# A change to a kernel

A Trainium2 kernel in raw Bass. Each change is traced through the code before it is run; then its result is given, and at the end why.

## The inputs

The reference program's inputs, by name, type and shape:

~~~text
x: float32 [16, 512, 256]
ctx_1024: float32 [16, 1601, 256]
mask_BxS2_bk0: bool [16, 1601]
L0_xattn_Wq: float32 [256, 256]
L0_xattn_Wkv: float32 [256, 512]
L0_xattn_Wp: float32 [256, 256]
L0_xattn_bp: float32 [256]
L0_xattn_ln_g: float32 [16]
L0_xattn_ln_b: float32 [16]
L0_ffn_U1: float32 [256, 64]
L0_ffn_V1: float32 [64, 1024]
L0_ffn_b1: float32 [1024]
L0_ffn_U2: float32 [1024, 64]
L0_ffn_V2: float32 [64, 256]
L0_ffn_b2: float32 [256]
L1_xattn_Wq: float32 [256, 16]
L1_xattn_bq: float32 [16]
L1_xattn_Wk: float32 [256, 16]
L1_xattn_bk: float32 [16]
L1_xattn_Wv: float32 [256, 16]
L1_xattn_bv: float32 [16]
L1_xattn_Wout: float32 [256, 256]
L1_xattn_bout: float32 [256]
L1_ffn_phi: float32 [256, 64, 32]
L1_ffn_W: float32 [64, 256, 256]
L1_ffn_b: float32 [64, 256]
~~~

## The kernel

This version passes the check below. Parts that the changes do not touch are left out, as marked.

~~~python
from contextlib import ExitStack
import concourse.bass as bass
from concourse import mybir
ALU = mybir.AluOpType
ACT = mybir.ActivationFunctionType
AX = mybir.AxisListType
F32 = mybir.dt.float32
BF16 = mybir.dt.bfloat16
I32 = mybir.dt.int32
P = 128
B, S, D = 16, 512, 256
NK = 1601
QT = S // P
KC = -(-NK // P)
KL = NK - (KC - 1) * P
H, HD = 16, 16
HG = 4
G = H // HG
NP = 6 * HD
NR = NP + 3
# ... lines 21 to 23 left out
A1 = 16
NS, SP_, NE = 2048, 32, 64
# ... lines 26 to 30 left out
STEPS = G * KC
GELU_C = 0.7978845608028654
GELU_A = 0.044715
def key_rows(c):
    return P if c < KC - 1 else KL
# ... lines 36 to 46 left out
    at = []
# ... lines 48 to 50 left out
    for i, label in enumerate(HEAD_BANK):
        head[label] = i * HEAD_PACE
    head["X", 4, 0] += 2.0
    for label, pos in head.items():
# ... lines 55 to 63 left out
    for label, pos in head.items():
# ... lines 65 to 144 left out
    for pos, _, of, label in sorted(at):
# ... lines 146 to 149 left out
SIGNALS = {
    "T": ("h_full", "h_free"), "K": ("h_full", "h_free"), "Q": ("h_full", "h_free"), "kv1": ("h_full", "h_free"),
    "X": ("h_full", "h_free", "pl_ready"), "ssq": ("ssq_done",), "kn": ("kn_ready",),
    "ln0v": ("ln0_var",), "ln0a": ("xn0_ready",),
    "attnT": ("t_mm", "t_act"), "proj": ("t_mm",), "v2": ("t_mm",), "xT": ("t_mm", "t_act"), "u1": ("t_mm", "t_act"),
    "V1": ("t_mm", "t_act"), "gpre": ("g_pre",), "gtanh": ("g_tanh",), "gpost": ("g_post",), "U2": ("t_mm",),
# ... lines 156 to 162 stand in the diff
    name = label[0]
    if name == "ld":
        return [(f"cin_loaded{label[1] % 2}", 16)]
# ... lines 166 to 174 left out
    value, at = {}, {}
    for it in range(-2, B + 1):
# ... lines 177 to 196 left out
def at(name, b, *label):
    return AT[(name, b) + label]
# ... lines 199 to 208 left out
def ring_uses():
# ... lines 210 to 221 left out
    last = {2: None, 3: None, 7: None}
    ring, homes, back = {}, [], {}
# ... lines 224 to 232 left out
        last[home] = i
        ring[use] = i
    return ring, homes, [(u, k) for u, k in order]
RING, HOMES, RING_ORDER = ring_uses()
def lent_until(b):
    return max(i for i, (_, k) in enumerate(RING_ORDER) if HOMES[i][0] == 7 and k < STEPS * (b + 1) + 38)
def layers(nc, x, ctx_in, mask, w, x3_d, xn_d, xnT_d, y_d, out):
    with ExitStack() as keep:
# ... lines 241 to 257 stand in the diff
        bank = [psum[:, i, :] for i in range(8)]
        S_BANK, V_BANK, H_BANK, T_BANK = (0, 1), 4, 5, (6, 7)
        k_d = nc.dram_tensor("k_planes", (B, 2, P, 3, NK), BF16, kind="Internal").ap()
# ... lines 261 to 263 left out
        wq = sb("wq", [P, 2, D])
        wkv = sb("wkv", [P, 2, 2 * D])
# ... lines 266 to 273 left out
        bq = sb("bq", [A1, 1])
        bkv = sb("bkv", [P, 1])
        sel = sb("sel", [P, P])
        wst = sb("wst", [P, D + 1])
# ... lines 278 to 280 left out
        gcol = sb("gcol", [P, 1])
        bcol = sb("bcol", [P, 1])
        mean_w = sb("mean_w", [P, 4, H])
        maskb = sb("maskb", [P, KC, B])
        cin = sb("cin", [P, 2, 4, D])
        cT = sb("cT", [P, 2, 2, S])
        kraw = sb("kraw", [P, 2, 4, D])
        sq = sb("sq", [P, 4, D])
        ssq = sb("ssq", [P, 4, H])
# ... lines 290 to 294 left out
        xk = sb("xk", [P, 2, S])
# ... lines 296 to 305 stand in the diff
        nr = sb("nr", [HG * QT, P])
        o_sb = sb("o_sb", [P, S])
        rec = sb("rec", [P, QT * HG])
        attn = sb("attn", [P, QT, D])
        xw = sb("xw", [P, QT, D])
        xn = sb("xn", [P, QT, D])
        xnT = sb("xnT", [P, 2, S])
        bst = sb("bst", [P, QT, 6])
        mv = sb("mv", [P, QT, 2])
        rs = sb("rs", [P, QT])
        pT = sb("pT", [P, S])
        hx = sb("hx", [P, 4, S])
        g_a = sb("g_a", [P, S])
        gt = sb("gt", [P, S])
        kv1T = sb("kv1T", [P, NK])
        kva = sb("kva", [P, KC, 3 * A1])
# ... lines 322 to 324 left out
        qa = sb("qa", [P, QT, P])
        ksum = sb("ksum", [P, 4, 4])
        onec = sb("onec", [A1, 1])
        qvar = sb("qvar", [P, QT])
        sg = sb("sg", [P, QT])
        powers = sb("powers", [P, 3])
        rs3 = sb("rs3", [P, QT])
# ... lines 332 to 337 stand in the diff
        setup_pool = sem("setup_pool")
        setup_pe = sem("setup_pe")
# ... lines 340 to 342 left out
        h_full = sem("h_full")
        h_free = sem("h_free")
        ssq_done = sem("ssq_done")
        kn_ready = sem("kn_ready")
        pl_ready = sem("pl_ready")
# ... lines 348 to 357 left out
        s_full = sem("s_full")
        s_exp = sem("s_exp")
        pv_mm = sem("pv_mm")
# ... lines 361 to 364 left out
        based = sem("based")
        t_mm = sem("t_mm")
        t_act = sem("t_act")
# ... lines 368 to 373 stand in the diff
        g_post = sem("g_post")
# ... lines 375 to 377 left out
        sc_inv = sem("sc_inv")
# ... lines 379 to 384 stand in the diff
                if 0 <= b < B and label[0] in steps:
                    steps[label[0]](b, *label[1:])
        def alone(it, steps):
            for s in range(STEPS):
                for place in range(3):
                    woven_steps(it, steps, s, place)
        block = st.enter_context(nc.Block())
# ... lines 392 to 399 stand in the diff
                (u2[:, :, :], w["L0_ffn_U2"].rearrange("(k p) n -> p k n", p=P)),
# ... lines 401 to 410 left out
            ]
# ... lines 412 to 426 stand in the diff
                prev = {0: (b - 1, 4, 0), 1: (b - 1, 3, 1), 2: (b, 0, 1), 3: (b, 1, 1), 4: (b, 2, 1)}[n]
                if prev[0] >= 0:
                    sp.wait_ge(h_full, at("h_full", prev[0], "T", *prev[1:]))
                if n == 1:
                    sp.dma_start(cin[:, i, :, :], x[b].rearrange("(t p) d -> p t d", p=P)).then_inc(cin_loaded[i], 16)
                elif n == 4:
                    sp.dma_start(cin[0:KL, i, 0, :], ctx_d[b, (KC - 1) * P:NK, :]).then_inc(cin_loaded[i], 16)
# ... lines 434 to 482 left out
            def load_tail(b):
# ... lines 484 to 489 left out
                for r in (0, 64):
                    sp.dma_start(kv1T[r:r + 32, 0:3 * S].rearrange("a (x n) -> a x n", n=P),
                                 kv1_d[b, 0:3].rearrange("i (j a) n -> a (i j) n", j=4)).then_inc(kv1_loaded, 16)
                    sp.dma_start(kv1T[r:r + 32, 3 * S:NK], kv1_d[b, 3][0:32, 0:NK - 3 * S]).then_inc(kv1_loaded, 16)
            def store_tail(b):
                sp.wait_ge(t_dve, at("t_dve", b, "res", 3, QT - 1))
                sp.dma_start(x3_d[b].rearrange("(p t) d -> p t d", t=QT), xw[:, :, :]).then_inc(x_stored, 16)
                sp.wait_ge(xn_ready, at("xn_ready", b, "lna", 3))
                sp.dma_start(xn_d[b].rearrange("(p t) d -> p t d", t=QT), xn[:, :, :]).then_inc(x_stored, 16)
                sp.wait_ge(t_act, at("t_act", b, "xT", 3, 1))
                sp.dma_start(xnT_d[b], xnT[:, :, :]).then_inc(x_stored, 16)
            def load_maxima(n):
                sp.wait_ge(nm_ready, n + 1)
# ... lines 503 to 513 stand in the diff
                for s in range(STEPS):
                    n, c = b * G + s // KC, s % KC
                    if c == MAX_STEP + 1 and n + 1 < B * G:
# ... lines 517 to 524 stand in the diff
            pool.wait_ge(ident_made, 1)
# ... lines 526 to 539 stand in the diff
                ins.then_inc(pool_step, 1)
                pool.wait_ge(pool_step, count[0])
            def first_norm(b):
                pool.wait_ge(ln0_var, at("ln0_var", b, "ln0v"))
                link(pool.tensor_scalar(rs0[:, :], mv0[:, :, 1], EPS, None, ALU.add))
                link(pool.tensor_tensor(rs0[:, :], rs0[:, :], powers[:, 0:1].broadcast_to((P, QT)), ALU.pow))
                for t in range(QT):
                    ins = pool.tensor_scalar(cin[:, 1, t, :], cin[:, 1, t, :], mv0[:, t, 0:1], rs0[:, t:t + 1],
                                             ALU.subtract, ALU.mult)
                ins.then_inc(xn0_ready, 1)
            def scaled(b, n):
# ... lines 551 to 558 left out
                src = kraw[:, n % 2, 0:m, :].rearrange("p c (h d) -> p c h d", h=H)
# ... lines 560 to 569 left out
            def base(b, k):
                if k == 1:
                    pool.wait_ge(xw_loaded, at("xw_loaded", b, "ldX"))
                else:
                    pool.wait_ge(xn_ready, at("xn_ready", b, "lna", k - 1))
                bias = (bpr, b2r, bor)[k - 1]
                pool.tensor_tensor(xw[:, :, :], xw[:, :, :], bias[:, None, :].broadcast_to((P, QT, D)),
                                   ALU.add).then_inc(based, 1)
            def normalised(b, k):
                pool.wait_ge(ln_var, at("ln_var", b, "lnv", k))
# ... lines 580 to 591 stand in the diff
                    pool.wait_ge(h_free, at("h_free", b, "V1", f))
                n = at("g_pre", b, "gpre", f)
                if n >= 3:
                    pool.wait_ge(g_post, n - 2)
                t, h = gts[f % 2][:, :], hx[:, f % 4, :]
                link(pool.tensor_tensor(t, h, h, ALU.mult))
# ... lines 598 to 603 stand in the diff
                pool.tensor_tensor(h, h, t, ALU.add).then_inc(g_post, 1)
            def keys_centred(b):
                pool.wait_ge(kv1_loaded, at("kv1_loaded", b, "ldX"))
                pool.wait_ge(km_ready, at("km_ready", b, "kmr"))
                pool.tensor_scalar(kv1T[:, :], kv1T[:, :], kmean[:, 0:1], None, ALU.subtract).then_inc(kc_ready, 1)
            def score_inverse(b):
                pool.wait_ge(sc_var, at("sc_var", b, "cse"))
                link(pool.tensor_tensor(sg[:, :], qvar[:, :], powers[:, 1:2].broadcast_to((P, QT)), ALU.pow))
                link(pool.tensor_scalar(sg[:, :], sg[:, :], 1e-8, None, ALU.add))
# ... lines 613 to 642 stand in the diff
                    pe.wait_ge(cin_loaded[i], at(f"cin_loaded{i}", b, "ld", n))
# ... lines 644 to 646 left out
                else:
                    for h in range(2):
                        last = tr(hb[:, h * KL:(h + 1) * KL], cin[0:KL, i, 0, h * P:(h + 1) * P], ident[0:KL, 0:KL])
                last.then_inc(h_full, 1)
# ... lines 651 to 662 stand in the diff
                                  start=(k == 0), stop=(k == 1))
# ... lines 664 to 670 stand in the diff
                        last = mm(hb[32 * j:32 * j + 32, 0:w], w1kv[:, k, :], cT[:, n % 2, k, j * P:j * P + w],
# ... lines 672 to 678 stand in the diff
                        last = tr(hb[:, a * P:(a + 1) * P], kraw[:, n % 2, a, h * P:(h + 1) * P], ident[:, :])
# ... lines 680 to 682 left out
                last.then_inc(h_full, 1)
# ... lines 684 to 795 left out
            def keys_mean(b):
# ... lines 797 to 807 left out
            def covariance(b):
# ... lines 809 to 853 left out
            def layer_one_out(b, t):
                if t == 0:
                    pe.wait_ge(t_act, at("t_act", b, "o1"))
                if t >= 2:
                    pe.wait_ge(t_dve, at("t_dve", b, "res", 3, t - 2))
                mm((b6, b7)[t % 2][:, 0:D + 1], pT[:, t * P:(t + 1) * P], wst[:, :], start=True,
                   stop=True).then_inc(t_mm, 1)
            steps = {"T": transpose_in, "K": keys_values, "Q": queries, "kv1": layer_one_keys, "X": transpose_heads,
                     "attnT": heads_transposed, "proj": project, "xT": transpose_x, "u1": ffn_rank, "V1": ffn_up,
# ... lines 863 to 875 stand in the diff
                    n = b * G + g
                    pieces = iter(pieces_of(b * STEPS + s))
# ... lines 878 to 903 left out
            alone(B, steps)
        @block.scalar
        def _(act):
# ... lines 907 to 916 stand in the diff
                    fn(cT[:, 0, :, 0:KL], hb[:, 0:2 * KL].rearrange("p (h k) -> p h k", h=2),
                       ACT.Copy).then_inc(h_free, 1)
# ... lines 919 to 922 left out
            def keys_values(b, c):
# ... lines 924 to 929 stand in the diff
                fn(kraw[0:m, n % 2, a, :], hb[0:m, 0:D], ACT.Copy)
                if a == 0:
                    squares_free(b, n)
# ... lines 933 to 938 stand in the diff
                fn(sq[:, 2 * i:2 * i + 2, :].rearrange("p a d -> p (a d)"), hb, ACT.Square).then_inc(h_free, 1)
# ... lines 940 to 946 stand in the diff
                   accum_out=ksum[0:r, b % 4, i:i + 1]).then_inc(h_free, 1)
            def transposed_heads(b, n, h):
# ... lines 949 to 954 stand in the diff
                fn(xk[:, i, 0:m], hb[:, 0:m], ACT.Identity, bias=bcol[:, 0:1], scale=gcol[:, 0:1])
                fn(pl[:, i, 0, 0:m], hb[:, 0:m], ACT.Identity, bias=bcol[:, 0:1], scale=gcol[:, 0:1]).then_inc(h_free, 1)
            def exponentials(b, g, c, j):
                m, k = key_rows(c), STEPS * b + KC * g + c
                act.wait_ge(s_full, 4 * k + j + 1)
                if j == 0 and k >= 2:
                    act.wait_ge(pv_mm, k - 1)
                fn(probs[0:m, 4 * (k % 2) + j, :], bank[S_BANK[j % 2]][0:m, :], ACT.Exp,
                   scale=float(HD) ** 0.5).then_inc(s_exp, 1)
# ... lines 964 to 976 left out
            def ffn_up(b, f):
                if f < 4:
                    act.wait_ge(t_mm, at("t_mm", b, "V1", f))
                    src, signal = b6, t_act
                else:
                    act.wait_ge(h_full, at("h_full", b, "V1", f))
                    src, signal = hb, h_free
# ... lines 984 to 993 left out
            def layer_one_exp(b, p):
# ... lines 995 to 997 left out
                act.wait_ge(h_full, at("h_full", b, "s1", p))
                fn(hx[0:m, c % 4, :], hb[0:m, :], ACT.Exp, bias=maskb[0:m, c, b:b + 1]).then_inc(h_free, 1)
                if c + 1 < KC:
                    act.wait_ge(t_mm, at("t_mm", b, "s1", p))
                    fn(hx[:, c % 4 + 1, :], b6, ACT.Exp, bias=maskb[:, c + 1, b:b + 1]).then_inc(t_act, 1)
            def layer_one_copied(b):
                act.wait_ge(t_mm, at("t_mm", b, "pv1", 3))
                fn(pT[:, :], b7, ACT.Copy).then_inc(t_act, 1)
            steps = {"T": transposed_in, "K": keys_values, "Q": queries, "kv1": layer_one_keys, "X": transposed_heads,
                     "attnT": lambda b, h: to_xnT(b, h, "attnT", h), "xT": lambda b, k, h: to_xnT(b, h, "xT", k, h),
# ... lines 1008 to 1013 stand in the diff
                    n = b * G + g
# ... lines 1015 to 1026 left out
        def _(dve):
            v = nc.vector
            hb = bank[H_BANK]
            b6, b7 = bank[T_BANK[0]], bank[T_BANK[1]]
            made = [0]
            def setup(ins):
                made[0] += 1
                ins.then_inc(setup_dve, 1)
# ... lines 1035 to 1083 stand in the diff
                ins.then_inc(dve_step, 1)
                dve.wait_ge(dve_step, count[0])
            def first_moments(b):
                dve.wait_ge(cin_loaded[1], at("cin_loaded1", b, "ld", 1))
                for t in range(QT):
                    ins = v.bn_stats(bst0[:, t, :], cin[:, 1, t, :])
                link(ins)
                for t in range(QT):
                    ins = v.bn_aggr(mv0[:, t, :], bst0[:, t, :])
                ins.then_inc(ln0_var, 1)
            def square_sums(b, n):
# ... lines 1095 to 1113 left out
            def maxima_rows(n):
                r = RING["max", n]
                src = bank[HOMES[r][0]][0:HG * QT, 0:P]
# ... lines 1117 to 1136 left out
            def residual(b, k, i):
# ... lines 1138 to 1142 left out
                else:
                    src = (b6, b7)[i % 2]
                    link(v.reciprocal(rs3[:, i:i + 1], src[:, D:D + 1]))
                    v.scalar_tensor_tensor(out=xw[:, i, :], in0=src[:, 0:D], scalar=rs3[:, i:i + 1], in1=xw[:, i, :],
                                           op0=ALU.mult, op1=ALU.add).then_inc(t_dve, 1)
            def row_sums(b, k, t):
                dve.wait_ge(t_dve, at("t_dve", b, "res", k, t if k == 3 else t // 2))
                v.bn_stats(bst[:, t, :], xw[:, t, :]).then_inc(ln_sum, 1)
            def moments(b, k):
                dve.wait_ge(ln_sum, at("ln_sum", b, "bns", k, QT - 1))
# ... lines 1153 to 1158 stand in the diff
                v.tensor_scalar(kmean[:, :], kmean[:, :], 1.0 / NK, None, ALU.mult).then_inc(km_ready, 1)
            def covariance(b):
                dve.wait_ge(t_mm, at("t_mm", b, "cov"))
                v.tensor_scalar(cov[:, :], b6[0:A1, 0:A1], 1.0 / (NK - 1), None, ALU.mult).then_inc(t_dve, 1)
            def covariance_queries(b):
                dve.wait_ge(t_mm, at("t_mm", b, "cq"))
                v.tensor_tensor(cq, b6[0:A1, :], q1T[:, :], ALU.mult).then_inc(t_dve, 1)
# ... lines 1166 to 1168 left out
            def scale_queries(b):
                dve.wait_ge(sc_inv, at("sc_inv", b, "sgp"))
                for r in (0, 64):
                    ins = v.tensor_tensor(qa[:, :, r:r + A1], b6[:, A1:(QT + 1) * A1].rearrange("p (t d) -> p t d", d=A1),
                                          sg[:, :, None].broadcast_to((P, QT, A1)), ALU.mult)
                ins.then_inc(t_dve, 1)
# ... lines 1175 to 1177 left out
            def layer_one_values(b):
                dve.wait_ge(t_mm, at("t_mm", b, "v1"))
# ... lines 1180 to 1188 stand in the diff
            maxima_rows(0)
            for k in range(-AHEAD, 0):
                for p in pieces_of(k):
                    row_piece(*p)
            for b in range(B):
                for s in range(STEPS):
# ... lines 1195 to 1212 left out
                    woven_steps(b, steps, s, 2)
                    piece()
# ... lines 1215 to 1222 stand in the diff
    RING = 10
    AHEAD = RING - QT
# ... lines 1225 to 1229 left out
    lg_d = nc.dram_tensor("logit_scratch", (PAIRS, QT, P, NSL, 2 * SL), F32, kind="Internal").ap()
    with ExitStack() as st:
# ... lines 1232 to 1239 stand in the diff
        xnb = sb("xnb", [P, 2, QT, D])
        slT = sb("slT", [P, 2, 2, 2, SL])
# ... lines 1242 to 1257 left out
        x3 = [xnb[:, i, :, :] for i in range(2)] + [
            flat[:, 3 * YB + i * QT * D:3 * YB + (i + 1) * QT * D].rearrange("p (t d) -> p t d", d=D) for i in range(2)]
# ... lines 1260 to 1266 stand in the diff
        negs_made = sem("negs_made")
        l_mm = sem("l_mm")
# ... lines 1269 to 1292 left out
        o_ready = sem("o_ready")
        o_stored = [sem(f"o_stored{i}") for i in range(4)]
# ... lines 1295 to 1304 stand in the diff
                sp.dma_start(we[:, s % 2, :, :, :], w["L1_ffn_W"][s * EN:(s + 1) * EN].rearrange(
                    "n (k p) e -> p n k e", p=P)).then_inc(par_in[s % 2], 16)
# ... lines 1307 to 1319 left out
            def residual(b):
# ... lines 1321 to 1365 left out
        def _(pool):
            def normalise(n):
                d = disp[:, n % RING, :, :]
                pool.wait_ge(summed, n + 1)
                pool.tensor_tensor(d, d, rz[:, n % 2, None, :].broadcast_to((P, B, SL)),
                                   ALU.mult).then_inc(normed, 1)
            for n in range(TILES):
                normalise(n)
# ... lines 1374 to 1381 stand in the diff
                if u >= 4:
# ... lines 1383 to 1540 left out
        def _(dve):
            v = nc.vector
            v.memset(negs[:, :, :], -3.0e38).then_inc(negs_made, 1)
            def front(n):
                dve.wait_ge(l_copied, 4 * n + 4)
                d = disp[:, n % RING, :, :]
                base = 5 * n
# ... lines 1548 to 1563 left out
            def back(n):
                dve.wait_ge(exped, n + 1)
                d = disp[:, n % RING, :, :]
                base = 4 * n
# ... lines 1568 to 1637 left out
def kernel(**inputs):
# ... lines 1639 to 1651 left out
    x3_d = nc.dram_tensor("x3_scratch", (B, S, D), F32, kind="Internal").ap()
    xn_d = nc.dram_tensor("xn_scratch", (B, S, D), F32, kind="Internal").ap()
    xnT_d = nc.dram_tensor("xnT_scratch", (B, P, 2, S), F32, kind="Internal").ap()
    y_d = nc.dram_tensor("y_scratch", (B, NS, D), F32, kind="Internal").ap()
# ... lines 1656 to 1658 left out
~~~

## The check

Each version is built for the chip and then run in the instruction-level simulator with its race detector on. The run must end, and the outputs must be finite and agree with the reference within bounds. A version can fail by a data race, a semaphore race, a deadlock, NaN or inf, wrong values, a read of memory that it has not written, or a refusal by the build. The simulator fills memory that was never written with NaN and refuses most reads of bytes that still belong to an earlier tile.

## Change 1, to the kernel above

~~~diff
--- before.py
+++ after.py
@@ -156,7 +156,10 @@
     "pT2": ("t_act",), "q1": ("t_mm", "t_act"), "kc": ("kc_ready",), "km": ("t_mm",), "kmr": ("km_ready",), "cov": ("t_mm",), "cove": ("t_dve",), "cq": ("t_mm",),
     "cqe": ("t_dve",), "cs": ("t_mm",), "cse": ("sc_var",), "sgp": ("sc_inv",), "qs": ("t_dve",), "qaT": ("t_mm",), "q1a": ("t_dve",), "v1": ("t_mm",), "v1e": ("t_dve",),
     "pv1": ("t_mm",), "o1": ("t_act",), "out": ("t_mm",), "res": ("t_dve",), "bns": ("ln_sum",), "lnv": ("ln_var",),
-    "lna": ("xn_ready",), "base": ("based",)}
+    "lna": ("ln_root", "xn_ready"), "base": ("based",)}
+HEAD_ONLY = ("T", "K", "Q", "kv1", "X")
+def head_home(b, *label):
+    return 6 if b == 0 and label[0] in HEAD_ONLY and at("h_full", b, *label) % 2 == 0 else 5
 def plane_buffer(b, at, label):
     return (at[("pl_ready", b) + ("X",) + label[1:]] - 1) % 2
 def landed(b, label, at):
@@ -241,17 +244,22 @@
         sbk = lambda name, shape, dt=F32: keep.enter_context(nc.sbuf_tensor(name, shape, dt))
         ident = sbk("ident", [P, P])
         psum = keep.enter_context(nc.psum_tensor("psum", [P, 8, 512], F32))
-        stage_one(nc, x, ctx_in, mask, w, x3_d, xn_d, xnT_d, ident, psum)
-        stage_two(nc, w, x3_d, xn_d, xnT_d, y_d, out, ident, psum)
-NLOAD = 24 + 2 * (P // HD) + 4 + 1
+        xT = sbk("xT", [P, B, 2, S])
+        phi = sbk("phi", [P, 2, NS])
+        stage_one(nc, x, ctx_in, mask, w, x3_d, xn_d, xnT_d, ident, psum, xT, phi)
+        stage_two(nc, w, x3_d, xn_d, xnT_d, y_d, out, ident, psum, xT, phi)
+NLOAD = 22 + 4 + 1
 def planes_stored(b, i):
     return max(v for k, v in AT.items() if k[0] == f"pl_stored{i}" and k[1] <= b)
 def planes_before(use):
     return PLANES[use - 2]
 PLANES = {AT[("pl_ready", k[1], "X") + k[3:]] - 1: v for k, v in AT.items() if k[0].startswith("pl_stored")}
+SETUP_HEAD = 30
 SETUP_DVE = 51
+POOL_HEAD = 4
 SETUP_POOL = 8
-def stage_one(nc, x, ctx_d, mask, w, x3_d, xn_d, xnT_d, ident, psum):
+MASK_IN = SETUP_HEAD + 5
+def stage_one(nc, x, ctx_d, mask, w, x3_d, xn_d, xnT_d, ident, psum, xT, phi):
     with ExitStack() as st:
         sb = lambda name, shape, dt=F32: st.enter_context(nc.sbuf_tensor(name, shape, dt))
         sem = lambda name: st.enter_context(nc.semaphore(name))
@@ -296,10 +304,13 @@
         pl = sb("pl", [P, 2, 3, S], BF16)
         vst = sb("vst", [P, G, 4, HG, HV])
         kv1s = sb("kv1s", [P, P])
-        kst = [sb(f"kst{g}", [P, HG, NK], BF16) for g in range(G)]
-        qst = [sb(f"qst{g}", [P, HG, S], BF16) for g in range(G)]
+        stacks = xT[:, :, :, :].rearrange("p b k s -> p (b k s)").bitcast(BF16)
+        KN, QN = HG * NK, HG * S
+        kst = [stacks[:, g * KN:(g + 1) * KN].rearrange("p (j n) -> p j n", j=HG) for g in range(G)]
+        qst = [stacks[:, G * KN + g * QN:G * KN + (g + 1) * QN].rearrange("p (j n) -> p j n", j=HG)
+               for g in range(G - 1)] + [sb("qst3", [P, HG, S], BF16)]
         vaug = sb("vaug", [P, 2, KC, GV])
-        probs = sb("probs", [P, 8, S])
+        probs = phi[:, :, :].rearrange("p k n -> p (k n)").rearrange("p (a s) -> p a s", a=8)
         mx = sb("mx", [P, 2, HG * QT, 4])
         nmx = sb("nmx", [P, HG * QT])
         nT = sb("nT", [HG * QT, 3, P], BF16)
@@ -332,6 +343,8 @@
         q1a = g_a[:, :]
         cq = gt[0:A1, :]
         gts = [g_a, gt]
+        first_in = sem("first_in")
+        cols_in = sem("cols_in")
         weights_in = sem("weights_in")
         ident_made = sem("ident_made")
         setup_dve = sem("setup_dve")
@@ -368,6 +381,7 @@
         t_dve = sem("t_dve")
         ln_sum = sem("ln_sum")
         ln_var = sem("ln_var")
+        ln_root = sem("ln_root")
         xn_ready = sem("xn_ready")
         g_pre = sem("g_pre")
         g_tanh = sem("g_tanh")
@@ -379,6 +393,7 @@
         pool_step = sem("pool_step")
         dve_step = sem("dve_step")
         x_stored = sem("x_stored")
+        early_in = sem("early_in")
         def woven_steps(it, steps, s, place):
             for of, label in WOVEN[s][place]:
                 b = it + of
@@ -392,8 +407,6 @@
         @block.sync
         def _(sp):
             loads = [
-                (wq[:, :, :], w["L0_xattn_Wq"].rearrange("(k p) n -> p k n", p=P)),
-                (wkv[:, :, :], w["L0_xattn_Wkv"].rearrange("(k p) n -> p k n", p=P)),
                 (wp[:, :, :], w["L0_xattn_Wp"].rearrange("(k p) n -> p k n", p=P)),
                 (u1[:, :, :], w["L0_ffn_U1"].rearrange("(k p) n -> p k n", p=P)),
                 (v1[:, :], w["L0_ffn_V1"]),
@@ -412,15 +425,10 @@
             for j in range(4):
                 loads.append((bkv[32 * j:32 * j + A1, :], w["L1_xattn_bk"].rearrange("(p a) -> p a", a=1)))
                 loads.append((bkv[32 * j + A1:32 * j + 32, :], w["L1_xattn_bv"].rearrange("(p a) -> p a", a=1)))
-            for j in range(P // HD):
-                loads.append((gcol[HD * j:HD * j + HD, :], w["L0_xattn_ln_g"].rearrange("(p a) -> p a", a=1)))
-                loads.append((bcol[HD * j:HD * j + HD, :], w["L0_xattn_ln_b"].rearrange("(p a) -> p a", a=1)))
             for j in range(4):
                 loads.append((probs[32 * j:32 * j + A1, :, :].rearrange("p a b -> p (a b)").rearrange(
                     "p (h n) -> p h n", h=H), w["L1_xattn_Wout"].rearrange("(h p) n -> p h n", p=A1)))
-            loads.append((kraw[0:B, :, :, :].rearrange("p a b c -> p (a b c)").bitcast(I32)[:, 0:NK], mask))
-            for dst, src in loads:
-                sp.dma_start(dst, src, allow_slow_non_contiguous=True).then_inc(weights_in, 16)
+            loads.append((hx[0:B, :, :].rearrange("p a b -> p (a b)").bitcast(I32)[:, 0:NK], mask))
             assert len(loads) == NLOAD
             def load_block(b, n):
                 i = n % 2
@@ -503,11 +511,26 @@
                 for r in range(3):
                     sp.dma_start(qst[n % G][96 + r:97 + r, :, :].rearrange("o j (t q) -> o (j t) q", q=P),
                                  nT[:, r, :]).then_inc(nm_loaded, 16)
+            def second_stage_loads():
+                sp.wait_ge(s_full, 4 * STEPS * B)
+                sp.wait_ge(pv_mm, KC * B * G)
+                sp.wait_ge(x_stored, at("x_stored", B - 2, "st3"))
+                sp.dma_start(phi[:, :, :], w["L1_ffn_phi"].rearrange("(k p) n q -> p k (n q)", p=P)).then_inc(early_in, 16)
+                for b0 in range(0, B, 4):
+                    b1 = min(b0 + 4, B - 1)
+                    sp.dma_start(xT[:, b0:b1, :, :], xnT_d[b0:b1].rearrange("b p k s -> p b k s")).then_inc(early_in, 16)
             steps = {"ld": load_block, "stV": store_values, "stkv1": store_keys_one, "stX": store_planes,
                      "ldS": load_stacks, "ldV": load_values, "ldX": load_tail, "st3": store_tail}
-            sp.wait_ge(setup_dve, SETUP_DVE + 1)
-            sp.wait_ge(setup_pool, SETUP_POOL)
+            sp.dma_start(wq[:, :, :], w["L0_xattn_Wq"].rearrange("(k p) n -> p k n", p=P)).then_inc(first_in, 16)
+            sp.dma_start(wkv[:, :, :], w["L0_xattn_Wkv"].rearrange("(k p) n -> p k n", p=P)).then_inc(first_in, 16)
             alone(-2, steps)
+            for j in range(P // HD):
+                sp.dma_start(gcol[HD * j:HD * j + HD, :], w["L0_xattn_ln_g"].rearrange("(p a) -> p a", a=1),
+                             allow_slow_non_contiguous=True).then_inc(cols_in, 16)
+                sp.dma_start(bcol[HD * j:HD * j + HD, :], w["L0_xattn_ln_b"].rearrange("(p a) -> p a", a=1),
+                             allow_slow_non_contiguous=True).then_inc(cols_in, 16)
+            for dst, src in loads:
+                sp.dma_start(dst, src, allow_slow_non_contiguous=True).then_inc(weights_in, 16)
             alone(-1, steps)
             load_maxima(0)
             for b in range(B):
@@ -517,8 +540,13 @@
                         load_maxima(n + 1)
                     for place in range(3):
                         woven_steps(b, steps, s, place)
-            alone(B, steps)
+            for s in range(STEPS):
+                for place in range(3):
+                    woven_steps(B, steps, s, place)
+                if s == 0:
+                    second_stage_loads()
             sp.wait_ge(x_stored, at("x_stored", B - 1, "st3"))
+            sp.wait_ge(early_in, 16 * 5)
         @block.gpsimd
         def _(pool):
             pool.memset(ident[:, :], 0.0).then_inc(ident_made, 1)
@@ -526,14 +554,11 @@
             pool.affine_select(out=ident[:, :], in_=ident[:, :], compare_op=ALU.not_equal, fill=1.0,
                                base=0, pattern=[[-1, P]], channel_multiplier=1).then_inc(ident_made, 1)
             pool.wait_ge(ident_made, 2)
-            for g in range(G):
-                pool.memset(kst[g][96:NR, :, :], 1.0).then_inc(setup_pool, 1)
-                pool.wait_ge(setup_pool, g + 1)
             pool.memset(vst[:, :, :, :, :], 1.0).then_inc(setup_pool, 1)
             for i, e in enumerate((-0.5, 0.5, -1.0)):
                 pool.memset(powers[:, i:i + 1], e).then_inc(setup_pool, 1)
-            pool.wait_ge(setup_pool, SETUP_POOL)
-            pool.wait_ge(setup_dve, SETUP_DVE + 1)
+            pool.wait_ge(setup_pool, POOL_HEAD)
+            pool.wait_ge(setup_dve, SETUP_HEAD)
             count = [0]
             def link(ins):
                 count[0] += 1
@@ -580,12 +605,17 @@
                 if k == 1 and b >= 1:
                     pool.wait_ge(x_stored, at("x_stored", b - 1, "st3"))
                 link(pool.tensor_scalar(rs[:, :], mv[:, :, 1], EPS, None, ALU.add))
-                link(pool.tensor_tensor(rs[:, :], rs[:, :], powers[:, 0:1].broadcast_to((P, QT)), ALU.pow))
+                pool.tensor_tensor(rs[:, :], rs[:, :], powers[:, 0:1].broadcast_to((P, QT)), ALU.pow).then_inc(ln_root, 1)
+                pool.wait_ge(ln_root, at("ln_root", b, "lna", k))
+                if b == B - 1:
+                    return
                 for t in range(QT):
                     ins = pool.tensor_scalar(xn[:, t, :], xw[:, t, :], mv[:, t, 0:1], rs[:, t:t + 1],
                                              ALU.subtract, ALU.mult)
                 ins.then_inc(xn_ready, 1)
             def gelu_inside(b, f):
+                if b == B - 1:
+                    return
                 if f < 4:
                     pool.wait_ge(t_act, at("t_act", b, "V1", f))
                 else:
@@ -598,6 +628,8 @@
                 link(pool.tensor_scalar(t, t, GELU_A, 1.0, ALU.mult, ALU.add))
                 pool.tensor_tensor(t, t, h, ALU.mult).then_inc(g_pre, 1)
             def gelu_outside(b, f):
+                if b == B - 1:
+                    return
                 pool.wait_ge(g_tanh, at("g_tanh", b, "gtanh", f))
                 t, h = gts[f % 2][:, :], hx[:, f % 4, :]
                 link(pool.tensor_tensor(t, t, h, ALU.mult))
@@ -613,30 +645,31 @@
                 pool.tensor_tensor(sg[:, :], sg[:, :], powers[:, 2:3].broadcast_to((P, QT)), ALU.pow).then_inc(sc_inv, 1)
             steps = {"ln0a": first_norm, "kn": scaled, "X": planes, "base": base, "lna": normalised,
                      "gpre": gelu_inside, "gpost": gelu_outside, "kc": keys_centred, "sgp": score_inverse}
-            for it in range(-1, B + 1):
+            alone(-1, steps)
+            for g in range(G):
+                pool.memset(kst[g][96:NR, :, :], 1.0).then_inc(setup_pool, 1)
+                pool.wait_ge(setup_pool, POOL_HEAD + g + 1)
+            pool.wait_ge(setup_dve, SETUP_DVE + 1)
+            for it in range(B + 1):
                 alone(it, steps)
         @block.tensor
         def _(pe):
             mm = nc.tensor.matmul
             tr = nc.tensor.transpose
             pe.wait_ge(ident_made, 2)
-            pe.wait_ge(setup_dve, SETUP_DVE)
-            pe.wait_ge(setup_pool, SETUP_POOL)
-            mf = hx[:, :, :].rearrange("p a b -> p (a b)")
-            for c in range(KC):
-                m = key_rows(c)
-                last = tr(bank[0][0:m, B * c:B * c + B], mf[0:B, c * P:c * P + m], ident[0:B, 0:B])
-            last.then_inc(setup_pe, 1)
-            pe.wait_ge(setup_dve, SETUP_DVE + 1)
+            pe.wait_ge(setup_dve, SETUP_HEAD)
+            pe.wait_ge(setup_pool, POOL_HEAD)
             hb = bank[H_BANK]
             b6, b7 = bank[T_BANK[0]], bank[T_BANK[1]]
             def head_bank(b, *label):
                 n = at("h_full", b, *label)
-                if n >= 2:
-                    pe.wait_ge(h_free, n - 1)
+                back = 2 if b == 0 and label[0] in HEAD_ONLY else 1
+                if n > back:
+                    pe.wait_ge(h_free, n - back)
+                return bank[head_home(b, *label)]
             def transpose_in(b, n, h):
                 i = n % 2
-                head_bank(b, "T", n, h)
+                hb = head_bank(b, "T", n, h)
                 if n == 1:
                     pe.wait_ge(xn0_ready, at("xn0_ready", b, "ln0a"))
                 else:
@@ -651,12 +684,12 @@
             def keys_values(b, c):
                 n, m = block_of(c), key_rows(c)
                 a = c - chunks_of(n)[0]
-                head_bank(b, "K", c)
+                hb = head_bank(b, "K", c)
                 for k in range(2):
                     last = mm(hb[0:m, :], cT[:, n % 2, k, a * P:a * P + m], wkv[:, k, :], start=(k == 0), stop=(k == 1))
                 last.then_inc(h_full, 1)
             def queries(b, i):
-                head_bank(b, "Q", i)
+                hb = head_bank(b, "Q", i)
                 for a in range(2):
                     for k in range(2):
                         last = mm(hb[:, a * D:(a + 1) * D], cT[:, 1, k, (2 * i + a) * P:(2 * i + a + 1) * P], wq[:, k, :],
@@ -664,7 +697,9 @@
                 last.then_inc(h_full, 1)
             def layer_one_keys(b, i):
                 n, m = (0, 2, 3, 4)[i], min(S, NK - i * S)
-                head_bank(b, "kv1", i)
+                if b == 0 and i == 0:
+                    pe.wait_ge(weights_in, 16 * NLOAD)
+                hb = head_bank(b, "kv1", i)
                 for k in range(2):
                     for j in range(-(-m // P)):
                         w = min(P, m - j * P)
@@ -672,7 +707,7 @@
                                   start=(k == 0), stop=(k == 1), skip_group_check=True)
                 last.then_inc(h_full, 1)
             def transpose_heads(b, n, h):
-                head_bank(b, "X", n, h)
+                hb = head_bank(b, "X", n, h)
                 pe.wait_ge(kn_ready, at("kn_ready", b, "kn", n))
                 if n < 4:
                     for a in range(4):
@@ -863,13 +898,23 @@
                      "U2": ffn_down, "v2": ffn_out, "q1": layer_one_queries, "km": keys_mean, "v1": layer_one_tokens,
                      "cov": covariance, "cq": covariance_queries, "cs": score_variances, "qaT": scaled_queries, "s1": layer_one_scores,
                      "pv1": layer_one_weigh, "out": layer_one_out}
+            def mask_columns():
+                pe.wait_ge(setup_dve, MASK_IN)
+                mf = hx[:, :, :].rearrange("p a b -> p (a b)")
+                for c in range(KC):
+                    m = key_rows(c)
+                    last = tr(bank[0][0:m, B * c:B * c + B], mf[0:B, c * P:c * P + m], ident[0:B, 0:B])
+                last.then_inc(setup_pe, 1)
             alone(-1, steps)
+            mask_columns()
             for u in range(64):
                 row_piece(0, u)
             maxima(0)
             for k in range(-AHEAD, 0):
                 for p in pieces_of(k):
                     row_piece(*p)
+            pe.wait_ge(setup_pool, SETUP_POOL)
+            pe.wait_ge(setup_dve, SETUP_DVE + 1)
             for b in range(B):
                 for s in range(STEPS):
                     g, c = s // KC, s % KC
@@ -907,10 +952,11 @@
             fn = nc.scalar.activation
             hb = bank[H_BANK]
             b6, b7 = bank[T_BANK[0]], bank[T_BANK[1]]
-            act.wait_ge(setup_dve, SETUP_DVE + 1)
-            act.wait_ge(setup_pool, SETUP_POOL)
+            act.wait_ge(setup_dve, SETUP_HEAD)
+            act.wait_ge(setup_pool, POOL_HEAD)
             def transposed_in(b, n, h):
                 act.wait_ge(h_full, at("h_full", b, "T", n, h))
+                hb = bank[head_home(b, "T", n, h)]
                 if n < 4:
                     fn(cT[:, n % 2, h, :], hb, ACT.Copy).then_inc(h_free, 1)
                 else:
@@ -924,6 +970,7 @@
                 n, m = block_of(c), key_rows(c)
                 a, i = c - chunks_of(n)[0], (0, 2, 3, 4).index(n)
                 act.wait_ge(h_full, at("h_full", b, "K", c))
+                hb = bank[head_home(b, "K", c)]
                 if a == 0 and (b, i) != (0, 0):
                     act.wait_ge(v_stored, at("v_stored", b, "stV", i) - 16)
                 fn(vst[0:m, :, a, :, 0:HD], hb[0:m, D:2 * D].rearrange("p (g j d) -> p g j d", g=G, j=HG), ACT.Copy)
@@ -933,6 +980,7 @@
                 fn(sq[0:m, a, :], hb[0:m, 0:D], ACT.Square).then_inc(h_free, 1)
             def queries(b, i):
                 act.wait_ge(h_full, at("h_full", b, "Q", i))
+                hb = bank[head_home(b, "Q", i)]
                 fn(kraw[:, 1, 2 * i:2 * i + 2, :].rearrange("p a d -> p (a d)"), hb, ACT.Copy)
                 if i == 0:
                     squares_free(b, 1)
@@ -940,7 +988,10 @@
             def layer_one_keys(b, i):
                 m = min(S, NK - i * S)
                 act.wait_ge(h_full, at("h_full", b, "kv1", i))
-                if (b, i) != (0, 0):
+                hb = bank[head_home(b, "kv1", i)]
+                if (b, i) == (0, 0):
+                    act.wait_ge(weights_in, 16 * NLOAD)
+                else:
                     act.wait_ge(kv1_stored, at("kv1_stored", b, "stkv1", i) - 16)
                 r, w = (P, P) if m == S else (32, m)
                 fn(kv1s[0:r, 0:w], hb[0:r, 0:w], ACT.Identity, bias=bkv[0:r, 0:1],
@@ -949,6 +1000,7 @@
                 done = at("pl_ready", b, "X", n, h)
                 i, m = (done - 1) % 2, S if n < 4 else 2 * KL
                 act.wait_ge(h_full, at("h_full", b, "X", n, h))
+                hb = bank[head_home(b, "X", n, h)]
                 if done >= 3:
                     act.wait_ge(pl_ready, done - 2)
                     act.wait_ge(pl_stored[i], planes_before(done - 1))
@@ -1008,6 +1060,7 @@
                      "u1": ffn_rank, "V1": ffn_up, "gtanh": gelu_tanh, "pT2": ffn_rank_out, "q1": layer_one_queries,
                      "s1": layer_one_exp, "o1": layer_one_copied}
             alone(-1, steps)
+            act.wait_ge(setup_dve, SETUP_DVE + 1)
             for b in range(B):
                 for s in range(STEPS):
                     g, c = s // KC, s % KC
@@ -1035,49 +1088,54 @@
                 dve.wait_ge(setup_dve, made[0])
             for i in range(8):
                 setup(v.memset(bank[i], 0.0))
-            setup(v.memset(onec[:, :], 1.0))
-            setup(v.memset(kv1T[:, :], 0.0))
-            setup(v.memset(g_a[:, :], 0.0))
-            setup(v.memset(qa[:, :, :], 0.0))
+            setup(v.memset(kraw[:, :, :, :], 0.0))
+            setup(v.memset(mean_w[:, :, :], 0.0))
             setup(v.memset(ksum[:, :, :], 0.0))
-            setup(v.memset(sel[:, :], 0.0))
-            setup(v.memset(kva[:, :, :], 0.0))
-            setup(v.memset(kva[:, :, 2 * A1:2 * A1 + 1], 1.0))
-            setup(v.memset(wst[:, :], 0.0))
-            setup(v.memset(maskb[:, :, :], 0.0))
-            setup(v.memset(mean_w[:, :, :], 0.0))
-            dve.wait_ge(weights_in, 16 * NLOAD)
-            mf = hx[:, :, :].rearrange("p a b -> p (a b)")
-            setup(v.tensor_copy(mf[0:B, 0:NK], kraw[0:B, :, :, :].rearrange("p a b c -> p (a b c)").bitcast(I32)[:, 0:NK]))
+            dve.wait_ge(first_in, 32)
             for k in range(2):
                 for n, wt in ((k, wq[:, k, :]), (2 + k, wkv[:, k, 0:D])):
                     wh = wt.rearrange("p (h d) -> p h d", h=H)
                     setup(v.tensor_reduce(mean_w[:, n, :], wh, AX.X, ALU.add))
                     setup(v.tensor_scalar(mean_w[:, n, :], mean_w[:, n, :], 1.0 / HD, None, ALU.mult))
                     setup(v.tensor_tensor(wh, wh, mean_w[:, n, :, None].broadcast_to((P, H, HD)), ALU.subtract))
-            for j in range(4):
-                setup(v.tensor_reduce(wst[32 * j:32 * j + A1, 0:D],
-                                      probs[32 * j:32 * j + A1, :, :].rearrange("p a b -> p (a b)").rearrange(
-                                          "p (h n) -> p n h", h=H), AX.X, ALU.add))
-            dve.wait_ge(ident_made, 2)
-            for j in range(4):
-                setup(v.tensor_copy(wst[32 * j:32 * j + 32, D:D + 1],
-                                    ident[32 * j:32 * j + 32, 32 * j + A1:32 * j + A1 + 1]))
-            for j in range(4):
-                for r in (0, 64):
-                    setup(v.tensor_copy(sel[32 * j:32 * j + A1, r:r + A1],
-                                        ident[32 * j:32 * j + A1, 32 * j:32 * j + A1]))
-            setup(v.tensor_scalar(bq[:, :], bq[:, :], 1.0 / A1, None, ALU.mult))
+            setup(v.memset(onec[:, :], 1.0))
+            setup(v.memset(g_a[:, :], 0.0))
+            setup(v.memset(qa[:, :, :], 0.0))
+            setup(v.memset(sel[:, :], 0.0))
+            setup(v.memset(wst[:, :], 0.0))
+            setup(v.memset(maskb[:, :, :], 0.0))
+            dve.wait_ge(cols_in, 16 * 2 * (P // HD))
             setup(v.tensor_scalar(gcol[:, :], gcol[:, :], float(HD) ** 0.5, None, ALU.mult))
-            setup(v.memset(kraw[:, :, :, :], 0.0))
-            assert made[0] == SETUP_DVE, made
-            dve.wait_ge(setup_pe, 1)
-            v.tensor_scalar(maskb[:, 0:KC - 1, :], bank[0][:, 0:(KC - 1) * B].rearrange("p (c b) -> p c b", b=B),
-                            -1e-32, None, ALU.mult)
-            v.tensor_scalar(maskb[0:KL, KC - 1, :], bank[0][0:KL, (KC - 1) * B:KC * B],
-                            -1e-32, None, ALU.mult).then_inc(setup_dve, 1)
-            dve.wait_ge(setup_dve, SETUP_DVE + 1)
-            dve.wait_ge(setup_pool, SETUP_POOL)
+            assert made[0] == SETUP_HEAD, made
+            def setup_rest():
+                setup(v.memset(kv1T[:, :], 0.0))
+                setup(v.memset(kva[:, :, :], 0.0))
+                setup(v.memset(kva[:, :, 2 * A1:2 * A1 + 1], 1.0))
+                dve.wait_ge(weights_in, 16 * NLOAD)
+                mf = hx[:, :, :].rearrange("p a b -> p (a b)")
+                setup(v.tensor_scalar(bq[:, :], bq[:, :], 1.0 / A1, None, ALU.mult))
+                setup(v.tensor_copy(mf[0:B, 0:NK], mf[0:B, 0:NK].bitcast(I32)))
+                assert made[0] == MASK_IN, made
+                for j in range(4):
+                    setup(v.tensor_reduce(wst[32 * j:32 * j + A1, 0:D],
+                                          probs[32 * j:32 * j + A1, :, :].rearrange("p a b -> p (a b)").rearrange(
+                                              "p (h n) -> p n h", h=H), AX.X, ALU.add))
+                dve.wait_ge(ident_made, 2)
+                for j in range(4):
+                    setup(v.tensor_copy(wst[32 * j:32 * j + 32, D:D + 1],
+                                        ident[32 * j:32 * j + 32, 32 * j + A1:32 * j + A1 + 1]))
+                for j in range(4):
+                    for r in (0, 64):
+                        setup(v.tensor_copy(sel[32 * j:32 * j + A1, r:r + A1],
+                                            ident[32 * j:32 * j + A1, 32 * j:32 * j + A1]))
+                assert made[0] == SETUP_DVE, made
+                dve.wait_ge(setup_pe, 1)
+                v.tensor_scalar(maskb[:, 0:KC - 1, :], bank[0][:, 0:(KC - 1) * B].rearrange("p (c b) -> p c b", b=B),
+                                -1e-32, None, ALU.mult)
+                v.tensor_scalar(maskb[0:KL, KC - 1, :], bank[0][0:KL, (KC - 1) * B:KC * B],
+                                -1e-32, None, ALU.mult).then_inc(setup_dve, 1)
+                dve.wait_ge(setup_dve, SETUP_DVE + 1)
+            dve.wait_ge(setup_pool, POOL_HEAD)
             count = [0]
             def link(ins):
                 count[0] += 1
@@ -1153,6 +1211,34 @@
                 for t in range(QT):
                     ins = v.bn_aggr(mv[:, t, :], bst[:, t, :])
                 ins.then_inc(ln_var, 1)
+            def normalised(b, k):
+                if b < B - 1:
+                    return
+                dve.wait_ge(ln_root, at("ln_root", b, "lna", k))
+                for t in range(QT):
+                    ins = v.tensor_scalar(xn[:, t, :], xw[:, t, :], mv[:, t, 0:1], rs[:, t:t + 1], ALU.subtract, ALU.mult)
+                ins.then_inc(xn_ready, 1)
+            def gelu_inside(b, f):
+                if b < B - 1:
+                    return
+                if f < 4:
+                    dve.wait_ge(t_act, at("t_act", b, "V1", f))
+                else:
+                    dve.wait_ge(h_free, at("h_free", b, "V1", f))
+                n = at("g_pre", b, "gpre", f)
+                if n >= 3:
+                    dve.wait_ge(g_post, n - 2)
+                t, h = gts[f % 2][:, :], hx[:, f % 4, :]
+                link(v.tensor_tensor(t, h, h, ALU.mult))
+                link(v.tensor_scalar(t, t, GELU_A, 1.0, ALU.mult, ALU.add))
+                v.tensor_tensor(t, t, h, ALU.mult).then_inc(g_pre, 1)
+            def gelu_outside(b, f):
+                if b < B - 1:
+                    return
+                dve.wait_ge(g_tanh, at("g_tanh", b, "gtanh", f))
+                t, h = gts[f % 2][:, :], hx[:, f % 4, :]
+                link(v.tensor_tensor(t, t, h, ALU.mult))
+                v.tensor_tensor(h, h, t, ALU.add).then_inc(g_post, 1)
             def keys_mean(b):
                 dve.wait_ge(t_mm, at("t_mm", b, "km"))
                 link(v.tensor_reduce(kmean[:, :], b6[:, 0:4], AX.X, ALU.add))
@@ -1180,9 +1266,10 @@
                 bv = b6[:, 0:32 * KC].rearrange("p (c n) -> p c n", n=32)
                 v.tensor_copy(kva[:, 0:KC - 1, 0:2 * A1], bv[:, 0:KC - 1, :])
                 v.tensor_copy(kva[0:KL, KC - 1, 0:2 * A1], bv[0:KL, KC - 1, :]).then_inc(t_dve, 1)
-            steps = {"ln0v": first_moments, "ssq": square_sums, "res": residual, "bns": row_sums, "lnv": moments, "kmr": keys_mean, "cove": covariance,
+            steps = {"lna": normalised, "gpre": gelu_inside, "gpost": gelu_outside, "ln0v": first_moments, "ssq": square_sums, "res": residual, "bns": row_sums, "lnv": moments, "kmr": keys_mean, "cove": covariance,
                      "cqe": covariance_queries, "cse": score_variances, "qs": scale_queries, "q1a": scaled_queries, "v1e": layer_one_values}
             alone(-1, steps)
+            setup_rest()
             for u in range(64):
                 row_piece(0, u)
             minus_maximum(0)
@@ -1215,8 +1302,7 @@
                     piece()
             heads_out(B * G - 1)
             alone(B, steps)
-def stage_two(nc, w, x3_d, xn_d, xnT_d, y_d, out, ident, psum):
-    phi_d = w["L1_ffn_phi"].rearrange("(k p) n q -> p k (n q)", p=P)
+def stage_two(nc, w, x3_d, xn_d, xnT_d, y_d, out, ident, psum, xT, phi):
     SL = P
     NSL = NS // SL
     EN = SL // SP_
@@ -1232,8 +1318,6 @@
         sb = lambda name, shape, dt=F32: st.enter_context(nc.sbuf_tensor(name, shape, dt))
         sem = lambda name: st.enter_context(nc.semaphore(name))
         bank = [psum[:, i, :] for i in range(8)]
-        xT = sb("xT", [P, B, 2, S])
-        phi = sb("phi", [P, 2, NS])
         disp = sb("disp", [P, RING, B, SL])
         we = sb("we", [P, 2, EN, 2, D])
         be = sb("be", [P, 2, D])
@@ -1260,7 +1344,6 @@
         exT = [flat[:, 4 * YB + i * S:4 * YB + (i + 1) * S] for i in range(4)]
         rc = sb("rc", [P, 4, QT])
         x_in = sem("x_in2")
-        phi_in = sem("phi_in")
         par_in = [sem(f"par_in{i}") for i in range(2)]
         xn_in = [sem(f"xn_in{i}") for i in range(2)]
         made = sem("made2")
@@ -1295,10 +1378,7 @@
         block = st.enter_context(nc.Block())
         @block.sync
         def _(sp):
-            sp.dma_start(phi[:, :, :], phi_d).then_inc(phi_in, 16)
-            for b4 in range(4):
-                sp.dma_start(xT[:, 4 * b4:4 * b4 + 4, :, :],
-                             xnT_d[4 * b4:4 * b4 + 4].rearrange("b p k s -> p b k s")).then_inc(x_in, 16)
+            sp.dma_start(xT[:, B - 1, :, :], xnT_d[B - 1]).then_inc(x_in, 16)
             def parameters(s):
                 if s >= 2:
                     sp.wait_ge(y_ready, PAIRS * (s - 1))
@@ -1374,8 +1454,7 @@
         @block.tensor
         def _(pe):
             mm = nc.tensor.matmul
-            pe.wait_ge(phi_in, 16)
-            pe.wait_ge(x_in, 64)
+            pe.wait_ge(x_in, 16)
             def logits(n, q):
                 u = 4 * n + q
                 s, t = n // QT, n % QT
~~~

### Trace

1. The diff, in order:
   - `SIGNALS["lna"]` gains `ln_root`. `head_home` alternates PSUM banks 5 and 6 for batch 0's head.
   - `xT` and `phi` move to outer scope. `NLOAD`, `SETUP_HEAD`, `POOL_HEAD` and `MASK_IN` are set.
   - `kst`, `qst[0..2]` alias `xT`; `probs` aliases `phi`.
   - Semaphores `first_in`, `cols_in`, `ln_root` and `early_in` are new.
   - SP loads are split and issued without the setup waits; `second_stage_loads` is added.
   - Pool's setup is split, and batch B-1's normalise and gelu go to DVE.
   - PE gets `mask_columns` after the prologue; ACT picks banks by `head_home`; DVE's setup is split.
   - Stage two loads only `xT[:, B-1]`.

2. Setup counts. Head: 8 banks + `kraw`, `mean_w`, `ksum` = 11; 2·2·3 = 12 gives 23; six memsets give 29; `gcol` gives 30 = `SETUP_HEAD`. Rest: three memsets 33, `bq` 34, the mask copy 35 = `MASK_IN`; `wst` 39, 43; `sel` 8 gives 51 = `SETUP_DVE`. Pool: 1 + 3 = 4, then 4 `kst` memsets = 8. Loads: 24 less `wq` and `wkv` is 22, and 16 columns are gone: 22 + 4 + 1 = 27. Every count agrees.

3. Does an alias overlap? `KN` = 4·1601 = 6404 and `QN` = 2048. Four `kst` end at 25616 and three `qst` at 31760 bf16 elements; `xT` holds 16·2·512·2 = 32768. `probs` needs 8·512 = 4096, and `phi` has 2·2048 = 4096. All are disjoint and even, so start bytes are aligned. Stage one drops 51232 + 12288 + 16384 = 79904 bytes per partition and adds 65536 + 16384 = 81920: growth of 2016 bytes. The whole total cannot be formed.

4. Startup cycle? DVE waits `first_in` 32 and `cols_in` 256. SP issues the former first, then `alone(-2)`, then the columns. `load_block` at -2 for n = 0, 1 has `prev` batch -1, so no wait. An `ld` with n = 2 at -2 would wait for PE's T, which waits `setup_dve` 30, which needs the columns: a cycle. The placement of `ld` is in omitted lines. Block 2 reuses the slot that T(0,0,1) frees, and T runs at iteration -1; nothing printed puts it earlier. Left open as a risk.

5. Weights used before they arrive? `wq` and `wkv` are centred within the 30. `gcol` is scaled after all of `cols_in`, which covers `bcol`. `w1kv` and `bkv` are first used by kv1: PE and ACT both do `wait_ge(weights_in, 16 * NLOAD)` at (0,0). Pool waits 52 before the tail's biases. The three new counters are awaited only at full totals, as the Trainium skill's DMA page requires for completion.

6. Two head banks. n = 1 goes to bank 5, n = 2 to bank 6; n = 3 waits `h_free` 1, n = 4 waits 2. Each is the release of the same parity's previous use. Batch 1's first use has `back` = 1 and waits for all earlier ones. All five PE writers take `hb` from `head_bank`, and the five ACT readers take it from `head_home` with the same label. PE and ACT then touch different banks, so the PSUM page's bank collision does not arise. Bank 6's tail use for batch 0 follows attention, which needs planes made from this head. The ring homes are 2, 3, 7.

7. Mask. The DMA puts int32 into `hx[0:B]`; DVE converts in place at equal addresses; PE waits 35, transposes to bank 0, which was memset in the head; DVE waits `setup_pe`. `hx` and bank 0 are next used after PE and ACT wait 52. The `probs` weights are reduced before 52, and exponentials come after it.

8. `kst[g][96:NR]` memsets now follow Pool's `alone(-1)`, possibly beside SP's `ldS`. The planes' rows are `NP` = 96, so the partitions should be disjoint. PE waits `setup_pool` 8 only after `row_piece(0, u)`. Those pieces find the maximum which rows 96 to 98 will hold, so 96 rows is what they can use; their operands are in omitted lines.

9. SP's lost waits on 52 and 8. `store_values` reads `vst` after ACT, which waited `POOL_HEAD`. `load_tail` writes `kv1T`, memset in `setup_rest`; its batch-0 data are awaited long after DVE passed 52, but SP itself need not have waited. SP's `load_maxima(0)` waits `nm_ready`, which DVE raises after `setup_rest`. That orders the memset before every later load.

10. Early loads over live data? `s_full` 4·52·16 = 3328 is every score matmul, and `pv_mm` 13·16·4 = 832 every use of `probs`. The skill says matmuls complete in program order. Row pieces precede the scores. `xnT_d[0:15]` is read after `x_stored` for B-2. The batches are 0:4, 4:8, 8:12, 12:15; with `phi` that is 5 DMAs, and SP waits 80. None of these waits needs work SP holds at iteration B, since PE's main loop ended at B-1.

11. Batch B-1 on DVE. Pool's `ln_root` follows `ln_var` and, for k = 1, `x_stored`, so DVE inherits those orders before writing `xn`. Pool's `base` waits `xn_ready`, now from DVE. DVE's gelu uses the same waits, and each dependent pair has a `link`. Operands are SBUF fp32, legal for DVE.

12. Could `g_pre` or `xn_ready` be met by another engine's increment? DVE's first increment for B-1 comes only after batch B-2's tail: Pool's k = 1 path waits the store, and V1 depends on it. `st3` of B-2 has thus passed its `xn_ready` wait. Could DVE's in-order queue block itself? Both engines follow one `WOVEN` order, with `lnv` before `lna` and `gtanh` between `gpre` and `gpost`, so waits point backwards.

13. Stage two: PE waits `x_in` 16 for batch 15. Batches 0 to 14 and `phi` landed before SP left stage one's block. SP also waits `x_stored` for B-1 before the block ends, covering `xnT_d[B - 1]`.

14. The riskiest new access is `second_stage_loads` writing `xT` and `phi` over stacks and `probs`; `sp.wait_ge(s_full, 4 * STEPS * B)` and `sp.wait_ge(pv_mm, KC * B * G)` close it. Residual risks are the unseen `ld` placement and 2016 more bytes. The forecast is a pass.

Verdict before the run: it passes the check (chance of passing: 79 in 100).

### Result

The version failed with a data race.

~~~text
RaceCondition: Single-core race (core 0)
WRITE(cT) without proper synchronization with prior op READ(cT) which is PE instruction #10, but this WRITE is only synchronized with PE instructions through #8.
Prior Instruction I-7426 :  PE Matmult out=[dt.float32@psum_set+2560:[[4096, 128], [1, 512]]] in=[dt.float32@wkv_set+512:[[1024, 128], [1, 512]], dt.float32@cT_set+512:[[2048, 128], [1, 128]]] start_tensor_calc=False stop_tensor_calc=True tile_size=(128, 128) tile_position=(0, 0)  update:S[h_full]++1
Current Instruction I-33443 : ACT Activation wait:S[h_full]>=2 out=[dt.float32@cT_set+512:[[2048, 128], [1, 512]]] in=[dt.float32@psum_set+3072:[[4096, 128], [1, 512]], 0, 1, 0] func=ActivationFunctionType.Copy  update:S[h_free]++1
~~~

## Trying a fix

The READ is PE's #10. It writes bank 5 (2560 = 5·512) from `wkv[:, 1, :]` and `cT[:, 0, 1, 0:128]`: the k = 1 matmul of `keys_values`. The WRITE is ACT's copy from bank 6 to `cT[:, 0, 1, :]`, waiting `h_full` 2. Two T steps of four transposes make #1 to #8; K is #9 and #10, use 3. Formerly `head_bank` waited `h_free` 2, so K also followed the second T's copy. Change 1's `back = 2` leaves `h_free` 1, which releases the bank but says nothing of that copy. Step 6 checked only banks. K, Q and kv1 all read `cT`; each needs the `h_free` of its block's last T, label 0 for block 4 and 1 otherwise. Waiting there keeps both banks. X already waits `kn_ready`.

~~~diff
--- before.py
+++ after.py
@@ -668,4 +668,6 @@
                     pe.wait_ge(h_free, n - back)
                 return bank[head_home(b, *label)]
+            def block_copied(b, n):
+                pe.wait_ge(h_free, at("h_free", b, "T", n, 0 if n == 4 else 1))
             def transpose_in(b, n, h):
                 i = n % 2
@@ -686,4 +688,5 @@
                 a = c - chunks_of(n)[0]
                 hb = head_bank(b, "K", c)
+                block_copied(b, n)
                 for k in range(2):
                     last = mm(hb[0:m, :], cT[:, n % 2, k, a * P:a * P + m], wkv[:, k, :], start=(k == 0), stop=(k == 1))
@@ -691,4 +694,5 @@
             def queries(b, i):
                 hb = head_bank(b, "Q", i)
+                block_copied(b, 1)
                 for a in range(2):
                     for k in range(2):
@@ -701,4 +705,5 @@
                     pe.wait_ge(weights_in, 16 * NLOAD)
                 hb = head_bank(b, "kv1", i)
+                block_copied(b, n)
                 for k in range(2):
                     for j in range(-(-m // P)):
~~~

Every matmul that reads `cT` now follows ACT's last copy of its block, and ACT's order covers the earlier half. PE issued that T before, and ACT can finish it without the waiting matmul, so no cycle forms. No counter or allocation changes; later batches already met this threshold through `back = 1`. The keys rest on the likely order of T labels in left-out lines. A second fault elsewhere in this broad change, hidden by so early a stop, is the main risk. Chance of passing: 77 in 100.

The patched version failed with a data race.

~~~text
RaceCondition: Serialization hazard (Pool instruction with Q7 core 6 writing SBUF partitions 96-111 then Pool instruction with Q7 core 0 writing SBUF partitions 96-111): the earlier instruction is Pool instruction #109 and engine Pool is only synchronized with Pool instructions through #108 when the current instruction issues; two Q7 cores both reading, or both writing, the same 16 SBUF partitions at the same time can corrupt data and hang the Pool engine (seen on trn2 hardware). Make the Pool engine wait for the earlier instruction's completion before it issues the current one.
Earlier instruction:
I-2511 :  PL TensorTensor wait:S[pool_step]>=80 out=[dt.bfloat16@pl_set+1024:[[3072, 128], [1, 130]]] in=[dt.float32@xk_set:[[1024, 128], [1, 130]], dt.bfloat16@pl_set+512:[[3072, 128], [1, 130]]] op=AluOpType.subtract  update:S[pl_ready]++1
Current instruction:
[cut]
~~~

### A second try, on top of the first

The `cT` race is gone and another one that it hid now shows: step 8 compared rows of `kst` but not Pool's cores. Pool's #109 subtracts over `xk`, 130 = 2·`KL` columns and 128 partitions, so it is `planes` for ("X", 4, 0) of batch 0. Its core 6 serves partitions 96 to 111. The current instruction is cut, but a Pool write whose core 0 has partitions 96 to 111 starts at 96: likely `pool.memset(kst[g][96:NR, :, :], 1.0)`. Change 1 moved that loop behind `alone(-1, steps)`, whose last subtract only raises `pl_ready` and has no `link`. "Only through #108" shows that no linked Pool instruction came between. Pool must wait for that `pl_ready` before the first memset. Later memsets already wait `setup_pool`, and no other printed Pool operand starts above partition 0.

~~~diff
--- before.py
+++ after.py
@@ -647,4 +647,5 @@
                      "gpre": gelu_inside, "gpost": gelu_outside, "kc": keys_centred, "sgp": score_inverse}
             alone(-1, steps)
+            pool.wait_ge(pl_ready, at("pl_ready", 0, "X", 4, 0))
             for g in range(G):
                 pool.memset(kst[g][96:NR, :, :], 1.0).then_inc(setup_pool, 1)
~~~

#109 raises `pl_ready` on completion, so the wait holds the first memset until core 6 has left partitions 96 to 111; the next ones are chained by `setup_pool`. Pool has already issued the increment, so it cannot block itself. The value is the count ACT and the plane stores use for that label. No space or total changes. The check has now passed the prologue's order only in part, so a third fault in the reused memory or the last batch's tail remains the main risk. Chance of passing: 73 in 100.

The patched version passed the check.

The run confirms both mends together: the `cT` readers follow ACT's copies, and the first `kst` memset follows Pool's last `planes` write. The waits in `queries` and `layer_one_keys` were not tested alone, and the patched version was not run on a chip. The patch cures both faults and keeps the two banks. For batches after 0 the PE waits add no order, so `b == 0` alone would do. The order of the T labels and the placing of the last plane write rest on left-out lines. The second message's current instruction is cut, so that it is a `kst` memset was inferred from its core and partitions.

## Why change 1 failed

The rule that decides the first fault is that a reader on one engine must be ordered after the writer on another engine, by a wait that proves the writer complete or by a chain of waits that leads back to it. The Trainium skill's architecture overview says that engines run in parallel and synchronise only through semaphores. Before the change `pe.wait_ge(h_free, n - 1)` gave this order for `cT` along with the bank's release. A chip would be harmed too (not run), since PE could multiply old bytes.

An operand that starts at partition 96 gives those partitions to another core than one that starts at 0, so where two Pool instructions both read, or both write, them in this way, Pool must wait for the earlier instruction's completion. Before the change the `kst` memsets ran in the setup, before any plane was written, and each was followed by a wait on `setup_pool`.

The trace in hindsight. Step 6 went wrong. It closed on "Each is the release of the same parity's previous use". That settles who may reuse a PSUM bank and leaves open who has filled `cT`. The same `.then_inc(h_free, 1)` that frees the bank also publishes ACT's copy, and `keys_values` had no other wait for it.

Step 8 looked at partitions for an overlap with SP's loads and at PE's readers. It did not ask which Pool instruction now precedes the moved memsets, or which core serves partition 96 in each.

Step 14 then ranked `second_stage_loads` as the riskiest access and passed over the weakened wait. Step 4's open risk and step 12's claim that all waits point backwards rest on an order that is not printed; the patched version ran to its end, so neither became a deadlock.

To carry over. When a change adds a second PSUM bank and loosens a release wait by one, list everything the old wait also ordered. Here `h_free` also announced ACT's copies into `cT`, which the very next matmul group may read. When it moves a Pool instruction, look at the earlier Pool instructions whose completion is not yet awaited.
